# Pool's steady-state row gathers: a filler memset after each indirect DMA, and the SBUF buffer it writes

A Trainium2 kernel in raw Bass, reviewed for correctness before it was run.

## The reference

~~~python
import numpy as np
import jax
import jax.numpy as jnp
def _softmax(x, axis=-1):
    return jax.nn.softmax(x, axis=axis)
def _gelu(x):
    return jax.nn.gelu(x, approximate=True)
def _silu(x):
    return jax.nn.silu(x)
def _sigmoid(x):
    return jax.nn.sigmoid(x)
def _layernorm(x, axis=-1, eps=1e-05):
    m = jnp.mean(x, axis=axis, keepdims=True)
    v = jnp.var(x, axis=axis, keepdims=True)
    return (x - m) / jnp.sqrt(v + eps)
def _scatter_add(tgt, idx, src, axis=0):
    return tgt.at[idx].add(src)
def _segment_sum(src, seg, n):
    return jax.ops.segment_sum(src, seg, n)
kernel_name = 'mk_gps_d1_gnn_r8_47cd07'
def setup_inputs(seed: int=0):
    np.random.seed(seed)
    _w = jnp.asarray
    def _rec_inputs():
        import jax
        import jax.numpy as jnp
        _gk = jax.random.key(seed)
        x = -0.0003713 + 1 * jax.random.normal(jax.random.fold_in(_gk, 1), (6250, 256), jnp.float32)
        _s = jax.random.randint(jax.random.fold_in(_gk, 2), (50000,), 0, 6250, jnp.int32)
        _d = jax.random.randint(jax.random.fold_in(_gk, 3), (50000,), 0, 6250, jnp.int32)
        _loop = jnp.arange(6250, dtype=jnp.int32)
        src = jnp.concatenate([_s, _d, _loop])
        dst = jnp.concatenate([_d, _s, _loop])
        _o = jnp.argsort(dst, stable=True)
        src = src[_o]
        dst = dst[_o]
        edge_attr_256 = -8.16379e-05 + 0.999858 * jax.random.normal(jax.random.fold_in(_gk, 12), (106250, 256), jnp.float32)
        return (x, src, dst, edge_attr_256)
    x, src, dst, edge_attr_256 = _rec_inputs()
    def _L0_gnn_setup():
        import jax, jax.numpy as jnp
        import numpy as np
        N_SRC = 6250
        N_DST = 6250
        E = 50000
        D_IN = 256
        D_OUT = 256
        key = jax.random.key(seed)
        k1, k2, k3, k4, k5 = jax.random.split(key, 5)
        src_feats = jax.random.normal(k1, (N_SRC, D_IN), dtype=jnp.float32)
        edge_feats = jax.random.normal(k2, (E, D_IN), dtype=jnp.float32)
        src_idx = jax.random.randint(k3, (E,), 0, N_SRC, dtype=jnp.int32)
        dst_idx = jax.random.randint(k4, (E,), 0, N_DST, dtype=jnp.int32)
        fan_in, fan_out = (2 * D_IN, D_OUT)
        bound = np.sqrt(6.0 / (fan_in + fan_out))
        weights = jax.random.uniform(k5, (2 * D_IN, D_OUT), dtype=jnp.float32, minval=-bound, maxval=bound)
        h_bias = jnp.zeros((D_OUT,), dtype=jnp.float32)
        return {'src_feats': src_feats, 'edge_feats': edge_feats, 'src_idx': src_idx, 'dst_idx': dst_idx, 'weights': weights, 'h_bias': h_bias, 'num_dst': N_DST}
    _L0_gnn_all = _L0_gnn_setup()
    _L0_gnn_in = {k: v for k, v in _L0_gnn_all.items() if k in ('weights', 'h_bias')}
    del _L0_gnn_all
    def _L0_mix_setup():
        import jax, jax.numpy as jnp
        import numpy as np
        MIDC = 256
        HEADS = 8
        HEADC = MIDC // HEADS
        EPS = 1e-05
        def _ln(x, gamma, beta):
            mu = jnp.mean(x, axis=-1, keepdims=True)
            var = jnp.var(x, axis=-1, keepdims=True)
            return (x - mu) * jax.lax.rsqrt(var + EPS) * gamma + beta
        key = jax.random.key(seed)
        ks = jax.random.split(key, 8)
        B, HW, C = (8, 512, MIDC)
        s = 1.0 / np.sqrt(C)
        return {'x': jax.random.normal(ks[0], (B, HW, C), jnp.float32), 'w_qkv': jax.random.normal(ks[1], (C, 3 * C), jnp.float32) * s, 'b_qkv': jnp.zeros((3 * C,), jnp.float32), 'kln_g': jnp.ones((HEADC,), jnp.float32), 'kln_b': jnp.zeros((HEADC,), jnp.float32), 'vln_g': jnp.ones((HEADC,), jnp.float32), 'vln_b': jnp.zeros((HEADC,), jnp.float32), 'w1': jax.random.normal(ks[2], (C, C), jnp.float32) * s, 'b1': jnp.zeros((C,), jnp.float32), 'w2': jax.random.normal(ks[3], (C, C), jnp.float32) * s, 'b2': jnp.zeros((C,), jnp.float32)}
    _L0_mix_all = _L0_mix_setup()
    _L0_mix_in = {k: v for k, v in _L0_mix_all.items() if k in ('w_qkv', 'b_qkv', 'kln_g', 'kln_b', 'vln_g', 'vln_b', 'w1', 'b1', 'w2', 'b2')}
    del _L0_mix_all
    def _L0_ffn_setup():
        import math
        import jax, jax.numpy as jnp
        import numpy as np
        CAPACITY_FACTOR = 1.25
        TOP_K = 2
        LN_EPS = 1e-05
        def _layer_norm(x, gamma, beta):
            mu = jnp.mean(x, axis=-1, keepdims=True)
            var = jnp.var(x, axis=-1, keepdims=True)
            return (x - mu) * jax.lax.rsqrt(var + LN_EPS) * gamma + beta
        key = jax.random.key(seed)
        ks = jax.random.split(key, 4)
        B, S, D, F, E = (8, 512, 256, 512, 8)
        x = jax.random.normal(ks[0], (B, S, D), dtype=jnp.float32)
        Wr = jax.random.normal(ks[1], (D, E), dtype=jnp.float32) / np.sqrt(D)
        br = jnp.zeros((E,), jnp.float32)
        W1 = jax.random.normal(ks[2], (E, D, F), dtype=jnp.float32) / np.sqrt(D)
        b1 = jnp.zeros((E, F), jnp.float32)
        W2 = jax.random.normal(ks[3], (E, F, D), dtype=jnp.float32) / np.sqrt(F)
        b2 = jnp.zeros((E, D), jnp.float32)
        gamma = jnp.ones((D,), jnp.float32)
        beta = jnp.zeros((D,), jnp.float32)
        return {'x': x, 'Wr': Wr, 'br': br, 'W1': W1, 'b1': b1, 'W2': W2, 'b2': b2, 'gamma': gamma, 'beta': beta}
    _L0_ffn_all = _L0_ffn_setup()
    _L0_ffn_in = {k: v for k, v in _L0_ffn_all.items() if k in ('Wr', 'br', 'W1', 'b1', 'W2', 'b2', 'gamma', 'beta')}
    del _L0_ffn_all
    return {'x': x, 'src': src, 'dst': dst, 'edge_attr_256': edge_attr_256, 'L0_gnn_weights': _L0_gnn_in['weights'], 'L0_gnn_h_bias': _L0_gnn_in['h_bias'], 'L0_mix_w_qkv': _L0_mix_in['w_qkv'], 'L0_mix_b_qkv': _L0_mix_in['b_qkv'], 'L0_mix_kln_g': _L0_mix_in['kln_g'], 'L0_mix_kln_b': _L0_mix_in['kln_b'], 'L0_mix_vln_g': _L0_mix_in['vln_g'], 'L0_mix_vln_b': _L0_mix_in['vln_b'], 'L0_mix_w1': _L0_mix_in['w1'], 'L0_mix_b1': _L0_mix_in['b1'], 'L0_mix_w2': _L0_mix_in['w2'], 'L0_mix_b2': _L0_mix_in['b2'], 'L0_ffn_Wr': _L0_ffn_in['Wr'], 'L0_ffn_br': _L0_ffn_in['br'], 'L0_ffn_W1': _L0_ffn_in['W1'], 'L0_ffn_b1': _L0_ffn_in['b1'], 'L0_ffn_W2': _L0_ffn_in['W2'], 'L0_ffn_b2': _L0_ffn_in['b2'], 'L0_ffn_gamma': _L0_ffn_in['gamma'], 'L0_ffn_beta': _L0_ffn_in['beta']}
def reference(x, src, dst, edge_attr_256, L0_gnn_weights, L0_gnn_h_bias, L0_mix_w_qkv, L0_mix_b_qkv, L0_mix_kln_g, L0_mix_kln_b, L0_mix_vln_g, L0_mix_vln_b, L0_mix_w1, L0_mix_b1, L0_mix_w2, L0_mix_b2, L0_ffn_Wr, L0_ffn_br, L0_ffn_W1, L0_ffn_b1, L0_ffn_W2, L0_ffn_b2, L0_ffn_gamma, L0_ffn_beta):
    import jax
    import jax.numpy as jnp
    def _L0_gnn_ref(src_feats, edge_feats, src_idx, dst_idx, weights, h_bias, num_dst):
        import jax, jax.numpy as jnp
        import numpy as np
        N_SRC = 6250
        N_DST = 6250
        E = 50000
        D_IN = 256
        D_OUT = 256
        d = src_feats.shape[1]
        m = src_feats[src_idx] @ weights[:d] + edge_feats @ weights[d:]
        deg = jax.ops.segment_sum(jnp.ones((m.shape[0],), jnp.float32), dst_idx, num_segments=num_dst)
        norm = jnp.where(deg > 0, jax.lax.rsqrt(jnp.maximum(deg, 1.0)), 0.0)
        h = jax.ops.segment_sum(m * norm[dst_idx][:, None], dst_idx, num_segments=num_dst)
        return h + h_bias
    def _L0_mix_ref(x, w_qkv, b_qkv, kln_g, kln_b, vln_g, vln_b, w1, b1, w2, b2):
        import jax, jax.numpy as jnp
        import numpy as np
        MIDC = 256
        HEADS = 8
        HEADC = MIDC // HEADS
        EPS = 1e-05
        def _ln(x, gamma, beta):
            mu = jnp.mean(x, axis=-1, keepdims=True)
            var = jnp.var(x, axis=-1, keepdims=True)
            return (x - mu) * jax.lax.rsqrt(var + EPS) * gamma + beta
        B, HW, C = x.shape
        bias = x
        qkv = (x @ w_qkv + b_qkv).reshape(B, HW, HEADS, 3 * HEADC)
        qkv = qkv.transpose(0, 2, 1, 3)
        q, k, v = jnp.split(qkv, 3, axis=-1)
        k = _ln(k, kln_g, kln_b)
        v = _ln(v, vln_g, vln_b)
        kv = jnp.einsum('bhnd,bhne->bhde', k, v) / HW
        out = jnp.einsum('bhnd,bhde->bhne', q, kv)
        out = out.transpose(0, 2, 1, 3).reshape(B, HW, C)
        ret = out + bias
        h = jax.nn.gelu(ret @ w1 + b1, approximate=False)
        return h @ w2 + b2 + bias
    def _L0_ffn_ref(x, Wr, br, W1, b1, W2, b2, gamma, beta):
        import math
        import jax, jax.numpy as jnp
        import numpy as np
        CAPACITY_FACTOR = 1.25
        TOP_K = 2
        LN_EPS = 1e-05
        def _layer_norm(x, gamma, beta):
            mu = jnp.mean(x, axis=-1, keepdims=True)
            var = jnp.var(x, axis=-1, keepdims=True)
            return (x - mu) * jax.lax.rsqrt(var + LN_EPS) * gamma + beta
        B, S, D = x.shape
        E = Wr.shape[1]
        N = B * S
        K = TOP_K
        logits = jnp.mean(x, axis=1) @ Wr + br
        routing_weights = jax.nn.softmax(logits, axis=-1)
        capacity = float(math.ceil(N * CAPACITY_FACTOR / E))
        expected_loads = routing_weights.sum(axis=0) * (N / B)
        scale = jnp.where(expected_loads > capacity, capacity / expected_loads, 1.0)
        routing_weights = jax.nn.softmax(routing_weights * scale, axis=-1)
        rw_tok = jnp.broadcast_to(routing_weights[:, None, :], (B, S, E)).reshape(N, E)
        top_w, top_i = jax.lax.top_k(rw_tok, K)
        top_w = jax.nn.softmax(top_w, axis=-1)
        xf = x.reshape(N, D)
        h = jax.nn.gelu(jnp.einsum('nd,edf->enf', xf, W1) + b1[:, None, :], approximate=False)
        y = jnp.einsum('enf,efd->end', h, W2) + b2[:, None, :]
        w_dense = jnp.zeros((N, E), x.dtype).at[jnp.arange(N)[:, None], top_i].add(top_w)
        out = jnp.einsum('ne,end->nd', w_dense, y).reshape(B, S, D)
        out = _layer_norm(out + x, gamma, beta)
        return out
    xn = _layernorm(x, axis=-1)
    x = x + _L0_gnn_ref(xn, edge_attr_256, src, dst, L0_gnn_weights, L0_gnn_h_bias, 6250) + _L0_mix_ref(xn[None], L0_mix_w_qkv, L0_mix_b_qkv, L0_mix_kln_g, L0_mix_kln_b, L0_mix_vln_g, L0_mix_vln_b, L0_mix_w1, L0_mix_b1, L0_mix_w2, L0_mix_b2)[0]
    x = x + _L0_ffn_ref(_layernorm(x, axis=-1)[None], L0_ffn_Wr, L0_ffn_br, L0_ffn_W1, L0_ffn_b1, L0_ffn_W2, L0_ffn_b2, L0_ffn_gamma, L0_ffn_beta)[0]
    return x
_drawn_inputs = setup_inputs
def setup_inputs(seed=0):
    import zlib
    import numpy as np
    out = dict(_drawn_inputs(seed))
    spreads = {'L0_gnn_h_bias': (0.0, 0.1),
     'L0_mix_b_qkv': (0.0, 0.297),
     'L0_mix_kln_g': (1.0, 0.6),
     'L0_mix_kln_b': (0.0, 0.502),
     'L0_mix_vln_g': (1.0, 0.6),
     'L0_mix_vln_b': (0.0, 0.452),
     'L0_mix_b1': (0.0, 0.293),
     'L0_mix_b2': (0.0, 0.1),
     'L0_ffn_br': (0.0, 0.1),
     'L0_ffn_b1': (0.0, 0.634),
     'L0_ffn_b2': (0.0, 0.427),
     'L0_ffn_gamma': (1.0, 0.2),
     'L0_ffn_beta': (0.0, 0.271)}
    factors = {}
    for name, (base, spread) in spreads.items():
        noise = np.random.default_rng([zlib.crc32(name.encode()), seed]).standard_normal(out[name].shape)
        drawn = base * np.exp(spread * noise) if base else spread * noise
        out[name] = jnp.asarray(drawn.astype(out[name].dtype))
    for name, factor in factors.items():
        out[name] = (out[name] * factor).astype(out[name].dtype)
    return out
~~~

## The kernel before

This version passed the check below.

Parts that the change does not touch are left out, as marked.

~~~python
from contextlib import ExitStack
import concourse.bass as bass
from concourse import mybir
ALU = mybir.AluOpType
ACT = mybir.ActivationFunctionType
AX = mybir.AxisListType.X
F32 = mybir.dt.float32
F32R = mybir.dt.float32r
I32 = mybir.dt.int32
U32 = mybir.dt.uint32
ds = bass.ds
P = 128
N = 6250
D = 256
E = 106250
KC = D // P
TN = 125
NT = N // TN
CN = 2 * TN
NC = NT // 2
CW = 256
W = 32
ST = P // W
TS = 3
SE = P * TS
GT = ST * TS
GE = P * GT
FS = E // SE
FULL = FS * SE
FRESH = E - FULL
NS = FS + 1
NG = -(-NS // ST)
NQ = NG * TS
COLS = NS * TS
assert (NG - 1) * ST + 1 == NS
RS = 6
RC = 4
RN = RC * CN
PLANES = 2 * KC + 1
PASSES = NT
HEADS = 8
HC = D // HEADS
GR = 2 * HEADS
EX = 8
F = 512
FC = 2 * F // P
EPS = 1e-5
CAPACITY = float(-(-N * 5 // (4 * EX)))
BLK = 10
BLK_DVE = 2
RAW = RS
NB = NT // BLK
XN = 2
XC = 6
KV0 = 2
FOLD = KV0 + 2 * NT + 4
DONE = [min(NG, -(-(((c + 1) * CN * E) // (N * SE) + 4) // ST)) for c in range(NC)]
FIRST = -(-(FOLD + 10) // TS)
FIN = []
LAST = NC - 1
for c in range(LAST):
    FIN.append(max(DONE[c] + 2, FIN[-1] + 1 if c else 0, FIRST + 1 - (-6 * c // 5)))
MIX = []
for c in range(NC):
    MIX.append(max(TS * FIRST - 3 + TS * 6 * c // 5, TS * (FIN[c - XC] + 5) if c >= XC else 0))
STEPS = FIN[-1] + 4
assert MIX[0] >= FOLD + 7 and all(m <= TS * g - 3 for m, g in zip(MIX, FIN + [NG])) and len(set(MIX)) == NC
REFILLS = NC - RC + 1
EMPTIED = [min(sum(d + 1 <= g for d in DONE), REFILLS) for g in range(NG)]
assert len(set(DONE)) == NC and all(EMPTIED[g] >= min(sum(d <= g for d in DONE[:-1]) - 1, REFILLS) for g in range(NG))
assert DONE[LAST] == NG and DONE[LAST - 1] == NG - 2 and FIN[-1] == NG and FIN[-2] == NG - 3 and MIX[LAST] + 3 < TS * (NG - 1)
MASKED = 1.0e6
def wait_past(eng, semaphore, value):
    if not (isinstance(value, int) and value <= 0):
        eng.wait_ge(semaphore, value)
def gps_layer(nc, x, src_l, dst_l, edges, wgnn, hbias, wkv_l, wq_t, bkv_l, bq_l, kln_g, kln_b, vln_g, vln_b,
              w1, b1_l, w2, b2, wr, br, fw1, fb1_l, fw2, fb2, gamma, beta, out):
    ctx = ExitStack()
    with ctx:
        def alloc(stack):
            return lambda name, shape, dt=F32: stack.enter_context(nc.sbuf_tensor(name, shape, dt))
        def sem(name):
            return ctx.enter_context(nc.semaphore(name))
        table = nc.dram_tensor("xn_table", [N, D], F32, kind="Internal").ap()
        base_d = nc.dram_tensor("base_rows", [N, D], F32, kind="Internal").ap()
        xt_d = nc.dram_tensor("xt_cols", [NC, P, KC * CN], F32, kind="Internal").ap()
        sb = alloc(ctx)
        ident = sb("ident", [P, P])
        ones = sb("ones", [P, P])
        r2 = sb("r2", [TN, NT])
        nmr2 = sb("nmr2", [TN, NT])
        x2 = sb("x2", [TN, NT, D])
        half = sb("half", [TN, BLK])
        ok_i = sb("ok_i", [1, 1], I32)
        wr_sb = sb("wr_sb", [P, KC, EX])
        mean_c = sb("mean_c", [P, KC])
        mean_p = sb("mean_p", [P, KC, LAST])
        xle = sb("xle", [TN, 2, D])
        xte = sb("xte", [P, 2, KC, CN])
        rt = sb("rt", [1, 16, EX])
        rs = sb("rs", [1, 16])
        top_i = sb("top_i", [1, EX], U32)
        sums = ExitStack()
        sbs = alloc(sums)
        acc = sbs("acc", [P, PLANES, RN + W])
        edge_phase = ExitStack()
        sbe = alloc(edge_phase)
        ring = sbe("ring", [P, RS, ST, 2 * D])
        s32 = sbe("s32", [P, 3, GT, W])
        pair = sbe("pair", [P, ST, W])
        counts = sbe("counts", [P, 2, P], F32R)
        ones_r = sbe("ones_r", [P, P], F32R)
        iota = sbe("iota", [P, P])
        rel = sbe("rel", [P, COLS])
        src_sb = sbe("src_sb", [P, COLS], I32)
        idx = sbe("idx", [P, GT], I32)
        bwide = sbe("bwide", [P, NS])
        brow = sbe("brow", [1, NS], I32)
        okc = sbe("okc", [P, 8])
        nrm = sbe("nrm", [TN, 2])
        nrmc = sbe("nrmc", [P, 1])
        st6n = sbe("st6n", [TN, 2, 6])
        mvn = sbe("mvn", [TN, 2, 2])
        ven = sbe("ven", [TN, 2])
        sdn = sbe("sdn", [TN, 2])
        fl = sbe("fl", [P, 2 * D])
        fl_t = sbe("fl_t", [P, 4, P])
        wg = sbe("wg", [P, 4, D])
        lns = sbe("lns", [P, 4, HC])
        lncol = sbe("lncol", [P, 1])
        bq = sbe("bq", [P, KC])
        b1c = sbe("b1c", [P, KC])
        bm = sbe("bm", [P, KC])
        brows = sbe("brows", [TN, D])
        block_mask = sbe("block_mask", [P, P])
        kv_t = sbe("kv_t", [P, KC, P])
        xch = sbe("xch", [TN, XC, 2, D])
        xnr = sbe("xnr", [TN, XN, 2, D])
        xt = sbe("xt", [P, 2, KC, CN])
        st6 = sbe("st6", [TN, BLK, 6])
        mvs = sbe("mvs", [TN, 2, BLK, 2])
        ve = sbe("ve", [TN, 2, BLK])
        sdx = sbe("sdx", [TN, 2, BLK])
        st6g = sbe("st6g", [P, RAW * ST, 6])
        mvg = sbe("mvg", [P, RAW * ST, 2])
        veg = sbe("veg", [P, RAW * ST])
        sdg = sbe("sdg", [P, RAW * ST])
        rg = sbe("rg", [P, RAW * ST])
        nmrg = sbe("nmrg", [P, RAW * ST])
        r1 = sbe("r1", [TN, NT])
        nmr1 = sbe("nmr1", [TN, NT])
        tab_in = sbe("tab_in", [1, 3])
        zcol0 = sbe("zcol0", [P, 1])
        wq_sb = sbe("wq_sb", [P, KC, D])
        w1_sb = sbe("w1_sb", [P, KC, D])
        p_sb = sbe("p_sb", [P, KC, D])
        kv_part = ExitStack()
        sbk = alloc(kv_part)
        ksum = sbk("ksum", [TN, 2 * D])
        wstage = sbk("wstage", [P, KC, 2 * D])
        bkv = sbk("bkv", [TN, 2 * D])
        xc = sbk("xc", [TN, 2 * D])
        kvn = sbk("kvn", [TN, 2, 2 * D])
        lnst = sbk("lnst", [TN, 4, GR])
        hrows = sbk("hrows", [TN, D])
        iota_i = sbk("iota_i", [P, P], I32)
        wmean = sbk("wmean", [P, KC * GR])
        kv_part.close()
        mix_part = ExitStack()
        sbm = alloc(mix_part)
        w2_sb = sbm("w2_sb", [P, KC, D])
        hm = sbm("hm", [P, KC, CN])
        mix_part.close()
        edge_phase.close()
        sums.close()
        sbx = alloc(ctx)
        xtl = sbx("xtl", [P, 2, KC, CN])
        fw1_st = sbx("fw1_st", [P, 2, KC, F])
        fw2_st = sbx("fw2_st", [P, 2, FC // 2, D])
        fw1_hi = sbx("fw1_hi", [P, KC, 2 * F], F32R)
        fw1_lo = sbx("fw1_lo", [P, KC, 2 * F], F32R)
        fw2_hi = sbx("fw2_hi", [P, FC, D], F32R)
        fw2_lo = sbx("fw2_lo", [P, FC, D], F32R)
        fb1c = sbx("fb1c", [P, FC])
        fb2r = sbx("fb2r", [1, 2, D])
        grow = sbx("grow", [TN, D])
        berow = sbx("berow", [TN, D])
        b2w = sbx("b2w", [TN, D])
        wts = sbx("wts", [P, 2])
        xl = sbx("xl", [TN, 2, 2, D])
        xf_hi = sbx("xf_hi", [P, KC, CW], F32R)
        xf_lo = sbx("xf_lo", [P, KC, CW], F32R)
        h32 = sbx("h32", [P, FC, CW])
        h_hi = sbx("h_hi", [P, 2, FC, CW], F32R)
        h_lo = sbx("h_lo", [P, 2, FC, CW], F32R)
        xlb = sbx("xlb", [TN, 2, 2, D])
        xb = sbx("xb", [TN, 2, 2, D])
        o_sb = sbx("o_sb", [TN, 2, 2, D])
        res = sbx("res", [TN, 2, 2, D])
        st6x = sbx("st6x", [TN, 2, 6])
        mvx = sbx("mvx", [TN, 2, 2])
        vex = sbx("vex", [TN, 2, 2])
        nmx = sbx("nmx", [TN, 2, 2])
        rx = sbx("rx", [TN, 2, 2])
        bnx = sbx("bnx", [TN, 2, 2])
        bank = [ctx.enter_context(nc.psum_tensor(f"bank{b}", [P, 512], F32)) for b in range(2)]
        ps_t = ctx.enter_context(nc.psum_tensor("ps_t", [P, 1024], F32))
        bank += [ps_t[:, 0:512], ps_t[:, 512:1024]]
        bank += [ctx.enter_context(nc.psum_tensor(f"bank{b}", [P, 512], F32)) for b in range(4, 8)]
        ps_seg = [bank[0], bank[1]]
        ps_y, ps_f, ps_xt, ps_kv, ps_acc = bank[3:8]
        DEG = P
        sum_row = kvn[0:1, :, :].rearrange("p a (b d) -> p (a b) d", d=D)
        x_all = x2
        floor = fl[0:1, 0:NS]
        laps = kvn[:, :, :].rearrange("p a d -> p (a d)")[0:1, 0:2 * NS].rearrange("p (a s) -> p a s", a=2)
        planes = ps_t[:, 0:PLANES * P].rearrange("p (c n) -> p c n", c=PLANES)
        ring_flat = ring[:, :, :, :].rearrange("p r s d -> p (r s d)")
        dst_i = wg[:, :, :].rearrange("p c n -> p (c n)")[:, 0:COLS].bitcast(I32)
        rel_tmp = wstage[:, :, :].rearrange("p c n -> p (c n)")[:, 0:COLS]
        rel_s = rel[:, :].rearrange("p (s k) -> p s k", k=TS)
        ge32 = ring_flat[:, 0:GT * D].rearrange("p (k d) -> p k d", d=D)
        gx32 = ring_flat[:, GT * D:2 * GT * D].rearrange("p (k d) -> p k d", d=D)
        ghot = ring_flat[:, 2 * GT * D:2 * GT * D + GT * P].rearrange("p (k n) -> p k n", n=P)
        def wide(ap, n, m):
            return ap.unsqueeze(2).broadcast_to([ap.shape[0], n, m])
        s_dst, s_src, s_wkv, s_par = (sem(f"s_{n}") for n in ("dst", "src", "wkv", "par"))
        s_w2, s_rw, s_fb = s_wkv, s_src, s_par
        W2, ROUTER, FFN_ROWS = 16 * 2 + 16, 16 + 32, 16 * 11 + 16 * 6
        s_load = [sem(f"s_load{b}") for b in range(NB)]
        s_x = s_load
        s_st, s_mv, s_vx0, s_sx0, s_rc0, s_r1, s_xn, s_xnp, s_tab, s_zero = (sem(f"s_{n}") for n in (
            "st", "mv", "vx0", "sx0", "rc0", "r1", "xn", "xnp", "tab", "zero"))
        s_gst, s_gmv, s_gve, s_gsd, s_grc, s_gr, s_raw = (sem(f"s_{n}") for n in ("gst", "gmv", "gve", "gsd", "grc", "gr", "raw"))
        s_id, s_const, s_iota, s_mask, s_d, s_dp, s_rel, s_wprep, s_ok, s_lap = (sem(f"s_{n}") for n in (
            "id", "const", "iota", "mask", "d", "dp", "rel", "wprep", "ok", "lap"))
        s_tile, s_part, s_mean, s_lne, s_ltr, s_lxe = s_gve, s_gsd, s_grc, s_gr, s_iota, s_lap
        TILE, PART, MEAN, LNE, LTR, LXE = 2, 2, 2, 2, 2, N // RN + 1
        s_lte, LTE = s_tab, 32 * NB
        s_e, s_gat = ([sem(f"s_{n}{u}") for u in range(RS)] for n in ("e", "gat"))
        s_hot, s_pr, s_cnt, s_seg, s_fl, s_tp, s_acc = (sem(f"s_{n}") for n in ("hot", "pr", "cnt", "seg", "fl", "tp", "acc"))
        s_xm = [sem(f"s_xm{u}") for u in range(XN)]
        s_row = [sem(f"s_row{u}") for u in range(XC)]
        s_xt, s_xev, s_kvp, s_xc, s_sq, s_ve, s_sd, s_kd, s_kvn, s_ks, s_kva = (
            sem(f"s_{n}") for n in ("xt", "xev", "kvp", "xc", "sq", "ve", "sd", "kd", "kvn", "ks", "kva"))
        s_c, s_cp, s_cs = (sem(f"s_{n}") for n in ("c", "cp", "cs"))
        s_hp, s_hg, s_mp, s_b1, s_bs = (sem(f"s_{n}") for n in ("hp", "hg", "mp", "b1", "bs"))
        s_sums, s_br = (sem(f"s_{n}") for n in ("sums", "br"))
        s_ge, s_gi, s_gg, s_gv, s_gp, s_pa, s_pp, s_pv, s_carry = (sem(f"s_{n}") for n in (
            "ge", "gi", "gg", "gv", "gp", "pa", "pp", "pv", "carry"))
        s_prj, s_park, s_emp, s_spill, s_deg, s_pn, s_ps, s_sqd, s_nrm, s_x2, s_fs, s_fv, s_sdn, s_nrm2, s_r2, s_ne, s_tr, s_xe = (sem(f"s_{n}") for n in (
            "prj", "park", "emp", "spill", "deg", "pn", "ps", "sqd", "nrm", "x2", "fs", "fv", "sdn", "nrm2", "r2", "ne", "tr", "xe"))
        s_te = [sem(f"s_te{u}") for u in range(2)]
        s_rd, s_rp, s_ra, s_rm, s_top = (sem(f"s_{n}") for n in ("rd", "rp", "ra", "rm", "top"))
        s_fw1, s_fw2 = s_load[0:2], s_load[2:4]
        FW = 32 + 16
        s_b2w, s_w1h, s_w1l, s_w2s, s_w2h, s_w2l, s_bp = (sem(f"s_{n}") for n in (
            "b2w", "w1h", "w1l", "w2s", "w2h", "w2l", "bp"))
        s_xl2, s_xlb, s_xb, s_g2, s_od, s_rn, s_res, s_out = ([sem(f"s_{n}{u}") for u in range(2)] for n in (
            "xl2", "xlb", "xb", "g2", "od", "rn", "res", "out"))
        s_tl = [sem(f"s_tl{u}") for u in range(2)]
        s_xfh, s_xfl, s_g1, s_gel, s_hh, s_hl, s_xs, s_vx, s_rx, s_bnx, s_rg = (sem(f"s_{n}") for n in (
            "xfh", "xfl", "g1", "gel", "hh", "hl", "xs", "vx", "rx", "bnx", "rg"))
        block = ctx.enter_context(nc.Block())
        TABLE_DONE = 32 * NB
        def strips(t):
            return range(ST) if t < NG - 1 else range(1)
        def column(t, j, i):
            return (t * ST + j) * TS + i
        def arrived(q):
            u = q % RS
            return 16 * sum(len(strips(p // TS)) for p in range(u, q + 1, RS))
# ... lines 273 to 302 left out
        PER_PASS = (NG - 1) * GT + TS
        GE_PASS = 16 * (NG - 1) + 32
# ... lines 305 to 331 left out
        def _(sp):
            by_node = lambda a: a.rearrange("(p t) d -> p t d", t=NT)
            sp.dma_start(src_sb[:, :], src_l).then_inc(s_src, 16)
            sp.dma_start(dst_i, dst_l).then_inc(s_dst, 16)
            for b in range(NB):
                for a, z in ((0, 112), (112, TN)):
                    sp.dma_start(x_all[a:z, b * BLK:(b + 1) * BLK, :], by_node(x)[a:z, b * BLK:(b + 1) * BLK, :]).then_inc(s_x[b], 16)
            for b in range(NB):
                sp.wait_ge(s_xn, (BLK - BLK_DVE) * (b + 1))
                sp.wait_ge(s_xnp, BLK_DVE * (b + 1))
                for a, z in ((0, 112), (112, TN)):
                    sp.dma_start(by_node(table)[a:z, b * BLK:(b + 1) * BLK, :], x_all[a:z, b * BLK:(b + 1) * BLK, :]).then_inc(s_tab, 16)
            def edge_load(q):
                t, i = divmod(q, TS)
                u = q % RS
                wait_past(sp, s_seg, q - RS + 1)
                if t < NG - 1:
                    rows = edges[t * GE:(t + 1) * GE, :].rearrange("(j p k) d -> p j k d", p=P, k=TS)[:, :, i, :]
                    sp.dma_start(ring[:, u, :, D:2 * D], rows).then_inc(s_e[u], 16)
                else:
                    rows = edges[FULL + i:E:TS, :]
                    sp.dma_start(ring[0:rows.shape[0], u, 0, D:2 * D], rows).then_inc(s_e[u], 16)
            def mix_load(c):
                pair = lambda a: a[c * CN:(c + 1) * CN, :].rearrange("(t p) d -> p t d", p=TN)
                if c >= XN:
                    sp.wait_ge(s_xt, NT + c - XN + 1)
                    sp.wait_ge(s_b1, 2 * (c - XN) + 1)
                sp.dma_start(xnr[:, c % XN, :, :], pair(table)).then_inc(s_xm[c % XN], 16)
                if c >= XC:
                    sp.wait_ge(s_row[xslot(c)], stored(c - XC))
                    sp.wait_ge(s_x2, c - XC + 1)
                sp.dma_start(xch[:, xslot(c), :, :], pair(x)).then_inc(s_row[xslot(c)], 16)
            for q in range(RAW):
                edge_load(q)
            ok = verdict(sp)
            sp.dma_start(wstage[:, :, :], wkv_l.rearrange("(c p) d -> p c d", p=P)).then_inc(s_wkv, 16)
            sp.dma_start(bkv[:, :], bkv_l.partition_broadcast(TN)).then_inc(s_wkv, 16)
            for j, row in enumerate((kln_g, vln_g, kln_b, vln_b)):
                sp.dma_start(lns[:, j, :], row.partition_broadcast(P)).then_inc(s_par, 16)
            sp.dma_start(wg[:, :, :], wgnn.rearrange("(c p) d -> p c d", p=P)).then_inc(s_par, 16)
            sp.dma_start(wq_sb[:, :, :], wq_t.rearrange("(c p) d -> p c d", p=P)).then_inc(s_par, 16)
            sp.dma_start(bq[:, :], bq_l).then_inc(s_par, 16)
            sp.dma_start(w1_sb[:, :, :], w1.rearrange("(c p) d -> p c d", p=P)).then_inc(s_par, 16)
            sp.dma_start(b1c[:, :], b1_l).then_inc(s_par, 16)
            sp.dma_start(brows[:, :], b2.partition_broadcast(TN)).then_inc(s_par, 16)
            sp.dma_start(hrows[:, :], hbias.partition_broadcast(TN)).then_inc(s_par, 16)
            sp.dma_start(wr_sb[:, :, :], wr.rearrange("(c p) e -> p c e", p=P)).then_inc(s_rw, 16)
            sp.dma_start(rt[0:1, 0, :], br.partition_broadcast(1)).then_inc(s_rw, 16)
            sp.wait_ge(s_tab, TABLE_DONE)
            for q in range(TS * STEPS):
                if RAW <= q < NQ:
                    edge_load(q)
                if q == FOLD:
                    sp.wait_ge(s_kva, NT)
                    sp.dma_start(w2_sb[:, :, :], w2.rearrange("(c p) d -> p c d", p=P)).then_inc(s_w2, 16)
                if mix_at(q, 0) is not None:
                    mix_load(mix_at(q, 0))
            def group(it, k, g, width):
                sp.wait_ge(s_gp, it + 1)
                if width == GT:
                    sp.dma_start(ge32[:, :, :].rearrange("p (j i) d -> p j (i d)", i=TS),
                                 edges[ds(g * GE, GE), :].rearrange("(j p i) d -> p j (i d)", p=P, i=TS)).then_inc(s_ge, 16)
                else:
                    whole = FRESH // TS
                    sp.dma_start(ge32[0:whole, 0:TS, :].rearrange("p i d -> p (i d)"),
                                 edges[FULL:FULL + whole * TS, :].rearrange("(p i) d -> p (i d)", i=TS)).then_inc(s_ge, 16)
                    sp.dma_start(ge32[whole:whole + 1, 0:FRESH - whole * TS, :], edges[FULL + whole * TS:E, :].unsqueeze(0)).then_inc(s_ge, 16)
            def again(n):
                c = n - NC
                sp.wait_ge(s_x2, n)
                sp.wait_ge(s_row[xslot(n)], stored(n) - 16)
                sp.dma_start(xch[:, xslot(n), :, :], base_d[c * CN:(c + 1) * CN, :].rearrange("(t p) d -> p t d", p=TN)).then_inc(s_row[xslot(n)], 16)
                if n == 2 * NC - 1:
                    for c in range(NC):
                        sp.wait_ge(s_row[xslot(c)], stored(NC + c))
                    for u in range(2):
                        sp.wait_ge(s_te[u], 16 * len(range(u, 2 * LAST, 2)))
            general(sp, ok, group, after=again)
            sp.wait_ge(s_sums, 1)
            def fetch_turned(c):
                if c < LAST:
                    sp.wait_ge(s_te[c % 2], 16 * (c // 2 + 1))
                else:
                    sp.wait_ge(s_lte, LTE + 16)
                wait_past(sp, s_xfl, c - 1)
                sp.dma_start(xtl[:, c % 2, :, :], xt_d[c, :, :].rearrange("p (o n) -> p o n", o=KC)).then_inc(s_tl[c % 2], 16)
            fetch_turned(0)
            for c in range(NC - XC, NC):
                sp.wait_ge(s_row[xslot(c)], stored(c))
            for u in range(2):
                sp.wait_ge(s_te[u], 16 * len(range(u, LAST, 2)))
            fetch_turned(1)
            sp.wait_ge(s_top, 1)
            chosen = [sp.value_load(top_i[0:1, j:j + 1], min_val=0, max_val=EX - 1) for j in range(2)]
            for j, e in enumerate(chosen):
                sp.dma_start(fw1_st[:, j, :, :], fw1[ds(e, 1), :, :].rearrange("e (c p) f -> p (e c) f", p=P)).then_inc(s_fw1[j], 16)
            for j, e in enumerate(chosen):
                sp.dma_start(fb1c[:, j * (FC // 2):(j + 1) * (FC // 2)],
                             fb1_l[ds(e, 1), :, :].rearrange("e p f -> p (e f)")).then_inc(s_fb, 16)
                sp.dma_start(fb2r[0:1, j, :], fb2[ds(e, 1), :]).then_inc(s_fb, 16)
            for j, e in enumerate(chosen):
                sp.dma_start(fw2_st[:, j, :, :], fw2[ds(e, 1), :, :].rearrange("e (f p) d -> p (e f) d", p=P)).then_inc(s_fw2[j], 16)
            sp.dma_start(grow[:, :], gamma.partition_broadcast(TN)).then_inc(s_fb, 16)
            sp.dma_start(berow[:, :], beta.partition_broadcast(TN)).then_inc(s_fb, 16)
            def store(c):
                rows = out[c * CN:(c + 1) * CN, :].rearrange("(t p) d -> p t d", p=TN)
                sp.wait_ge(s_res[c % 2], c // 2 + 1)
                sp.dma_start(rows, res[:, c % 2, :, :]).then_inc(s_out[c % 2], 16)
            fetch_turned(2)
            for c in range(NC):
                if c + 3 < NC:
                    fetch_turned(c + 3)
                store(c)
            sp.wait_ge(s_out[0], 16 * (NC - NC // 2))
            sp.wait_ge(s_out[1], 16 * (NC // 2))
        @block.gpsimd
        def _(pool):
            pool.memset(ident[:, :], 0.0).then_inc(s_id, 1)
            pool.memset(zcol0[:, :], 0.0).then_inc(s_const, 1)
            pool.memset(ones[:, :], 1.0).then_inc(s_const, 1)
            pool.wait_ge(s_id, 1)
            pool.affine_select(out=ident[:, :], in_=ident[:, :], compare_op=ALU.not_equal, fill=1.0, base=0,
                               pattern=[[-1, P]], channel_multiplier=1).then_inc(s_id, 1)
            pool.memset(ones_r[:, :].bitcast(F32), 1.0).then_inc(s_const, 1)
            pool.memset(half[:, :], -0.5).then_inc(s_const, 1)
            pool.memset(tab_in[:, :], 1.0).then_inc(s_const, 1)
            pool.iota(iota_i[:, :], [[1, P]], base=0, channel_multiplier=0).then_inc(s_iota, 1)
            pool.memset(block_mask[:, :], 0.0).then_inc(s_mask, 1)
            pool.wait_ge(s_mask, 1)
            for j in range(P // HC):
                pool.memset(block_mask[j * HC:(j + 1) * HC, j * HC:(j + 1) * HC], 1.0 / N).then_inc(s_mask, 1)
            pool.wait_ge(s_mask, 1 + P // HC)
            pool.memset(xt[:, :, :, :], 0.0).then_inc(s_const, 1)
            edges_of = [0] + [min(ST * d, NS) for d in DONE[:-1]] + [NS]
            for c in range(NC):
                pool.memset(floor[0:1, edges_of[c]:edges_of[c + 1]], float(CN * c)).then_inc(s_const, 1)
            def gather(to, index, done, rows=table):
                pool.indirect_dma_start(
                    out=to, out_offset=None, in_=rows,
                    in_offset=bass.IndirectOffsetOnAxis(ap=index, axis=0),
                ).then_inc(done, 16)
            pool.wait_ge(s_src, 16)
            for q in range(RAW):
                t, i = divmod(q, TS)
                for j in range(ST):
                    c = column(t, j, i)
                    gather(ring[:, q, j, 0:D], src_sb[:, c:c + 1], s_gat[q], x)
            ok = verdict(pool)
            pool.wait_ge(s_tab, TABLE_DONE)
            for q in range(RAW, NQ):
                t, i = divmod(q, TS)
                wait_past(pool, s_seg, q - RS + 1)
                for j in strips(t):
                    c = column(t, j, i)
                    gather(ring[:, q % RS, j, 0:D], src_sb[:, c:c + 1], s_gat[q % RS])
            def group(it, k, g, width):
                pool.wait_ge(s_gp, it + 1)
                pool.sem_inc(s_carry, 1)
                pool.tensor_copy(idx[:, 0:width], src_sb[:, ds(g * GT, width)]).then_inc(s_gi, 1)
                pool.wait_ge(s_gi, it + 1)
                pool.sem_inc(s_carry, 1)
                for c in range(width):
                    gather(gx32[:, c, :], idx[:, c:c + 1], s_gg)
            def end(k):
                pool.wait_ge(s_gp, (k + 1) * NG + 1)
                pool.sem_inc(s_carry, 1)
                pool.inc_swdge_sem([s_gg], [16 * PER_PASS], mode="sub")
            general(pool, ok, group, end=end)
            pool.wait_ge(s_sums, 1)
            pool.wait_ge(s_top, 1)
            pool.wait_ge(s_b2w, 1)
            pool.wait_ge(s_fb, FFN_ROWS)
            def residual(c, u, i):
                pool.wait_ge(s_xl2[u], i * 2 + 2)
                wait_past(pool, s_od[u], i)
                pool.tensor_tensor(xlb[:, u, :, :], xl[:, u, :, :], b2w[:, :].unsqueeze(1).broadcast_to([TN, 2, D]),
                                   ALU.add).then_inc(s_xlb[u], 1)
            def step(c, u, i):
                if not (isinstance(c, int) and c + 1 >= NC):
                    residual(c + 1, 1 - u, i + u)
                wait_past(pool, s_res[u], i)
                pool.tensor_tensor(xb[:, u, :, :], x2[:, ds(c * 2, 2), :], berow[:, :].unsqueeze(1).broadcast_to([TN, 2, D]),
                                   ALU.add).then_inc(s_xb[u], 1)
                pool.wait_ge(s_vx, c * 2 + 2)
                wait_past(pool, s_bnx, c)
                pool.tensor_tensor(rx[:, u, :], vex[:, u, :], half[:, 0:2], ALU.pow).then_inc(s_rx, 1)
                pool.wait_ge(s_rx, c + 1)
                pool.tensor_tensor(bnx[:, u, :], nmx[:, u, :], rx[:, u, :], ALU.mult).then_inc(s_bnx, 1)
            residual(0, 0, 0)
            chunks(pool, step)
        @block.scalar
        def _(act):
            def copy(o, i):
                return nc.scalar.activation(o, i, ACT.Copy)
            def empty(a, z):
                return copy(acc[:, :, a:z], zcol0[:, :].unsqueeze(2).broadcast_to([P, PLANES, z - a]))
            act.wait_ge(s_const, 1)
            empty(0, RN + W).then_inc(s_zero, 1)
            act.wait_ge(s_const, 6 + NC)
            nc.scalar.activation(tab_in[:, 1:2], tab_in[:, 0:1], ACT.Sqrt)
            def block_roots(b):
                act.wait_ge(s_vx0, b + 1)
                nc.scalar.activation(sdx[:, b % 2, :], ve[:, b % 2, :], ACT.Sqrt).then_inc(s_sx0, 1)
            block_roots(0)
            for b in range(NB):
                act.wait_ge(s_r1, b + 1)
                for j in range(BLK - BLK_DVE):
                    t = b * BLK + j
                    if j == BLK - BLK_DVE - 1 and b + 1 < NB:
                        block_roots(b + 1)
                    nc.scalar.activation(x_all[:, t, :], x_all[:, t, :], ACT.Identity, bias=nmr1[:, t:t + 1],
                                         scale=r1[:, t:t + 1]).then_inc(s_xn, 1)
            for h in range(2):
                tiles = slice(h * RAW * ST // 2, (h + 1) * RAW * ST // 2)
                act.wait_ge(s_gve, h + 1)
                nc.scalar.activation(sdg[:, tiles], veg[:, tiles], ACT.Sqrt).then_inc(s_gsd, 1)
                act.wait_ge(s_gr, h + 1)
                for k in range(tiles.start, tiles.stop):
                    q, j = divmod(k, ST)
                    nc.scalar.activation(ring[:, q, j, 0:D], ring[:, q, j, 0:D], ACT.Identity, bias=nmrg[:, k:k + 1],
                                         scale=rg[:, k:k + 1]).then_inc(s_raw, 1)
            ok = verdict(act)
            def evict(t):
                act.wait_ge(s_seg, TS * (t + 1))
                wait_past(act, s_tp, t)
                copy(fl[:, :], ps_seg[t % 2][:, :]).then_inc(s_fl, 1)
            def degree_roots(c):
                act.wait_ge(s_nrm, 2 * c + 1)
                nc.scalar.activation(nrm[:, :], nrm[:, :], ACT.Sqrt).then_inc(s_sqd, 1)
            def park(c):
                act.wait_ge(s_prj, c + 1)
                act.wait_ge(s_nrm, 2 * c + 2)
                act.wait_ge(s_xt, 2 * c + 2)
                if c == 0:
                    act.wait_ge(s_tab, TABLE_DONE)
                for j in range(2):
                    parked = nc.scalar.activation(x2[:, 2 * c + j, :], ps_f[0:TN, j * D:(j + 1) * D], ACT.Copy, scale=nrm[:, j:j + 1])
                parked.then_inc(s_park, 1)
            def refill(c):
                act.wait_ge(s_prj, c + 1)
                empty(ring_columns(c), ring_columns(c) + CN).then_inc(s_emp, 1)
            def turned(n, width):
                act.wait_ge(s_xt, n + 1)
                if n < NT + 2:
                    wait_past(act, s_kvp, n - 1)
                else:
                    act.wait_ge(s_hp, n - NT - 1)
                copy(xt[:, n % 2, :, 0:width], ps_xt[:, 0:KC * width].rearrange("p (c n) -> p c n", c=KC)).then_inc(s_xev, 1)
            def squares(n):
                act.wait_ge(s_xc, n + 1)
                wait_past(act, s_kva, n - 1)
                nc.scalar.activation(kvn[:, n % 2, :], xc[:, :], ACT.Square).then_inc(s_sq, 1)
            def deviations(n):
                act.wait_ge(s_ve, n + 1)
                nc.scalar.activation(lnst[:, 2, :], lnst[:, 1, :], ACT.Sqrt).then_inc(s_sd, 1)
            def mix_weights():
                nc.scalar.activation(tab_in[:, 2:3], tab_in[:, 0:1], ACT.Gelu)
            def gelus(c):
                act.wait_ge(s_hp, c + 1)
                wait_past(act, s_mp, c)
                for f in range(KC):
                    gelu = nc.scalar.activation(hm[:, f, :], ps_kv[:, f * CW:f * CW + CN], ACT.Gelu, bias=bm[:, f:f + 1])
                gelu.then_inc(s_hg, 1)
            def store_base(c):
                act.wait_ge(s_bs, c + 1)
                act.dma_start(base_d[c * CN:(c + 1) * CN, :].rearrange("(t p) d -> p t d", p=TN),
                              xch[:, xslot(c), :, :]).then_inc(s_row[xslot(c)], 16)
            def row_roots(n):
                act.wait_ge(s_fv, n + 1)
                nc.scalar.activation(sdn[:, :], ven[:, :], ACT.Sqrt).then_inc(s_sdn, 1)
            def rows_normed(c):
                for j in range(2):
                    normed = nc.scalar.activation(xle[:, j, :], x2[:, 2 * c + j, :], ACT.Identity, bias=nmr2[:, 2 * c + j:2 * c + j + 1],
                                                  scale=r2[:, 2 * c + j:2 * c + j + 1])
                return normed
            def norm_rows(n):
                act.wait_ge(s_r2, n + 1 + n // LAST)
                wait_past(act, s_tr, n)
                rows_normed(n % LAST).then_inc(s_ne, 1)
            def norm_last():
                act.wait_ge(s_r2, NC)
                act.wait_ge(s_tr, LAST)
                rows_normed(LAST).then_inc(s_lne, 1)
            def keep_last():
                u = LAST % 2
                act.wait_ge(s_ltr, LTR + 1)
                act.wait_ge(s_te[u], 16 * len(range(u, LAST, 2)))
                copy(xte[:, u, :, :], ps_xt[:, 0:KC * CN].rearrange("p (c n) -> p c n", c=KC)).then_inc(s_lxe, 1)
                act.wait_ge(s_lxe, LXE + 1)
                act.dma_start(xt_d[LAST, :, :].rearrange("p (o n) -> p o n", o=KC), xte[:, u, :, :]).then_inc(s_lte, 16)
            def keep_turned(n):
                c = n % LAST
                act.wait_ge(s_tr, n + 1)
                wait_past(act, s_te[n % 2], 16 * (n // 2))
                for o in range(KC):
                    kept = nc.scalar.activation(xte[:, n % 2, o, :], ps_xt[:, o * CN:(o + 1) * CN], ACT.Copy, accum_out=mean_p[:, o, c:c + 1])
                kept.then_inc(s_xe, 1)
                act.wait_ge(s_xe, n + 1)
                act.dma_start(xt_d[c, :, :].rearrange("p (o n) -> p o n", o=KC), xte[:, n % 2, :, :]).then_inc(s_te[n % 2], 16)
            for q in range(TS * STEPS):
                t, i = divmod(q, TS)
                if i == 0 and 1 <= t <= NG:
                    evict(t - 1)
                if i == 0 and t == NG:
                    park(LAST - 1)
                if i == 1 and done_at(t, 1) is not None:
                    degree_roots(done_at(t, 1))
                if i == 2 and done_at(t, 1) is not None and t < NG - 1:
                    park(done_at(t, 1))
                    if done_at(t, 1) < REFILLS:
                        refill(done_at(t, 1))
# ... lines 643 to 1445 left out
_ARGS = (("x", "x"), ("src_l", None), ("dst_l", None), ("edges", "edge_attr_256"), ("wgnn", "L0_gnn_weights"),
# ... lines 1447 to 1451 left out
def kernel(**inputs):
# ... lines 1453 to 1472 left out
    for name, source in _ARGS:
        a = np.ascontiguousarray(laid[name] if source is None else np.asarray(inputs[source]))
        arrays[name] = a
        args.append(nc.dram_tensor(name, a.shape, mybir.dt.from_np(a.dtype), kind="ExternalInput").ap())
    out = nc.dram_tensor("out", (N, D), F32, kind="ExternalOutput").ap()
# ... lines 1478 to 1481 left out
~~~

## The change

The change spaces out the indirect row gathers that Pool issues for the edge phase, so that their descriptors reach the DMA engines at a steadier pace. After each gather Pool clears a dedicated scratch buffer `spacer` of 420 fp32 columns, which occupies the engine for a short, fixed time. Nothing reads the buffer, so the kernel's arithmetic and its semaphore protocol are meant to stay as they were.

~~~diff
--- before.py
+++ after.py
@@ -113,8 +113,9 @@
         iota = sbe("iota", [P, P])
         rel = sbe("rel", [P, COLS])
         src_sb = sbe("src_sb", [P, COLS], I32)
         idx = sbe("idx", [P, GT], I32)
+        spacer = sbe("spacer", [P, 420])
         bwide = sbe("bwide", [P, NS])
         brow = sbe("brow", [1, NS], I32)
         okc = sbe("okc", [P, 8])
         nrm = sbe("nrm", [TN, 2])
@@ -483,8 +484,9 @@
                 wait_past(pool, s_seg, q - RS + 1)
                 for j in strips(t):
                     c = column(t, j, i)
                     gather(ring[:, q % RS, j, 0:D], src_sb[:, c:c + 1], s_gat[q % RS])
+                    pool.memset(spacer[:, :], 0.0)
             def group(it, k, g, width):
                 pool.wait_ge(s_gp, it + 1)
                 pool.sem_inc(s_carry, 1)
                 pool.tensor_copy(idx[:, 0:width], src_sb[:, ds(g * GT, width)]).then_inc(s_gi, 1)
~~~

## The check

The check is the build for the chip, then a run in the instruction-level simulator with its race detector on. The run must end, and the outputs must be finite and agree with the reference within bounds. The ways it can end:

A. it passes
B. a data race: two accesses to the same memory (SBUF, PSUM or DRAM) that nothing orders, a PSUM bank conflict among them
C. a semaphore race: a wait that different increments can meet, or an increment or clear that is not ordered with a wait and can change what the wait sees
D. deadlock or hang: instructions wait on each other for ever, whether the build finds the cycle, the simulator stops, or the run times out
E. NaN or inf turns up in an output or on the way
F. wrong values: finite, but they differ from the reference by more than the check allows
G. a read of memory that was never written or still holds another tile's data, or an access out of bounds
H. the build refuses the kernel: no space, an operand or instruction that the hardware rules do not allow, or a check of the builder such as low-precision accumulation
I. the chip stops the program with an error

## The review, before the run

**Ordering of the spacer writes (highest risk).** `pool.memset(spacer[:, :], 0.0)` writes the same 128 x 420 words on every trip, with no `then_inc` and no wait on an earlier memset.

- The loop covers q from 6 to 209. Groups 2 to 68 give 67 x 3 x 4 = 804 gathers, and the last group gives 3, so there are 807 overlapping writes.
- `wait_past(pool, s_seg, q - RS + 1)` follows PE progress on ring slots. PE depends on gather completions, and a gather's DMA semaphore does not report that a Pool memset has finished. Within one q, up to four memsets have no wait between them at all.
- Elsewhere the kernel does not rely on Pool program order for overlapping writes. `block_mask` is cleared with `.then_inc(s_mask, 1)`, and `pool.wait_ge(s_mask, 1)` precedes the smaller memsets over it. ACT's two dummy activations into `tab_in` likewise use separate columns of it.
- The Trainium skill's GPSIMD Engine Reference says consecutive Pool instructions are not a barrier between Q7 cores. Each core rewrites its own partitions here and the value is always zero, so silicon would be harmless. A detector that asks for a completion edge would still report write against write.

**Reuse of the spacer's bytes.** `spacer` belongs to `edge_phase`, and the `sbx` tensors later reuse that region.

- From the start of `acc`, ignoring padding: `acc` is 20640 bytes, `ring` reaches 69792, `src_sb` ends at 83608 and `idx` at 83656. `spacer` is therefore about 83656 to 85336.
- In `sbx`, `h_hi` starts near 74696, and its second half spans about 82888 to 91080. `h_hi[:, 1]` lands on `spacer`.
- The last memset comes after the last gather and signals nobody. Pool then runs `pool.wait_ge(s_sums, 1)` and `pool.wait_ge(s_top, 1)`, which make Pool wait but publish nothing.
- The first visible later increment on the normal path is `s_xlb` in `residual(0, 0, 0)`. Whether the chunk 1 write of `h_hi` follows that increment depends on code left out. This is a second possible unordered write pair, even if same-engine writes are accepted.

**Shifted layout.** Tensors after `idx` move by about 1680 bytes, so `xch`, `xnr`, `xt` and `fl_t` meet other parts of the FFN buffers.
- SP waits on `s_row` for the last six chunks before it issues the FFN weight and row loads.
- Pool's FFN work waits on `s_fb`, and the hidden activations need those weights. Late `xch` traffic is therefore ordered before reuse.
- `xtl`, the weight stages and `fw*_hi/lo` lie over `acc` and `ring`, which do not move.

**Space.** Persistent tensors take about 59.6 KB. The widest edge-phase point was about 142.2 KB and becomes 143.9 KB. The total is about 203.5 KB plus padding, against about 213 KB usable. It fits.

**Semaphores.** No increment or wait was added or removed. `arrived(q)`, `s_gat`, `s_seg` and the SWDGE subtraction in `end` keep their counts. Safe.

**Deadlock.** The memset waits on nothing, so Pool only gets slower. Ring slots still recycle through `s_seg`. Safe.

**Uninitialised reads and numerics.** `spacer` is never read. Gather indices, ring destinations and arithmetic are unchanged. Safe if FFN writes follow the clears.

**Operand legality.** An fp32 SBUF memset over 128 partitions matches the other Pool memsets. Safe.

The least trusted place is the new memset: a repeated, unsignalled write to one buffer whose bytes are later reused. A pass needs the detector to accept in-order Pool writes and the hidden FFN schedule to put a Pool increment before `h_hi[:, 1]` is written. The visible code closes neither point.

Chances: A 38%, B 54%, C 1%, D 1%, E 1%, F 1%, G 1%, H 2%, I 1%.

Forecast: B.

## The result

The version failed with a data race.

~~~text
RaceCondition: Single-core race (core 0)
WRITE(spacer) without proper synchronization with prior op WRITE(spacer) which is Pool instruction #70, but this WRITE is only synchronized with Pool instructions through #44.
Prior Instruction I-1122 :  PL Memset out=[dt.float32@spacer_set:[[420, 128], [1, 420]]] mode=Const constant=0 
Current Instruction I-1126 :  PL Memset out=[dt.float32@spacer_set:[[420, 128], [1, 420]]] mode=Const constant=0 
~~~

## The repair

A later version passed the same check. Against the failing version:

~~~diff
--- before.py
+++ after.py
@@ -232,18 +232,19 @@
         s_x = s_load
         s_st, s_mv, s_vx0, s_sx0, s_rc0, s_r1, s_xn, s_xnp, s_tab, s_zero = (sem(f"s_{n}") for n in (
             "st", "mv", "vx0", "sx0", "rc0", "r1", "xn", "xnp", "tab", "zero"))
         s_gst, s_gmv, s_gve, s_gsd, s_grc, s_gr, s_raw = (sem(f"s_{n}") for n in ("gst", "gmv", "gve", "gsd", "grc", "gr", "raw"))
         s_id, s_const, s_iota, s_mask, s_d, s_dp, s_rel, s_wprep, s_ok, s_lap = (sem(f"s_{n}") for n in (
             "id", "const", "iota", "mask", "d", "dp", "rel", "wprep", "ok", "lap"))
         s_tile, s_part, s_mean, s_lne, s_ltr, s_lxe = s_gve, s_gsd, s_grc, s_gr, s_iota, s_lap
         TILE, PART, MEAN, LNE, LTR, LXE = 2, 2, 2, 2, 2, N // RN + 1
         s_lte, LTE = s_tab, 32 * NB
+        s_space, SPACED = s_mask, 1 + P // HC
         s_e, s_gat = ([sem(f"s_{n}{u}") for u in range(RS)] for n in ("e", "gat"))
         s_hot, s_pr, s_cnt, s_seg, s_fl, s_tp, s_acc = (sem(f"s_{n}") for n in ("hot", "pr", "cnt", "seg", "fl", "tp", "acc"))
         s_xm = [sem(f"s_xm{u}") for u in range(XN)]
         s_row = [sem(f"s_row{u}") for u in range(XC)]
         s_xt, s_xev, s_kvp, s_xc, s_sq, s_ve, s_sd, s_kd, s_kvn, s_ks, s_kva = (
             sem(f"s_{n}") for n in ("xt", "xev", "kvp", "xc", "sq", "ve", "sd", "kd", "kvn", "ks", "kva"))
         s_c, s_cp, s_cs = (sem(f"s_{n}") for n in ("c", "cp", "cs"))
         s_hp, s_hg, s_mp, s_b1, s_bs = (sem(f"s_{n}") for n in ("hp", "hg", "mp", "b1", "bs"))
         s_sums, s_br = (sem(f"s_{n}") for n in ("sums", "br"))
@@ -473,25 +474,29 @@
                 ).then_inc(done, 16)
             pool.wait_ge(s_src, 16)
             for q in range(RAW):
                 t, i = divmod(q, TS)
                 for j in range(ST):
                     c = column(t, j, i)
                     gather(ring[:, q, j, 0:D], src_sb[:, c:c + 1], s_gat[q], x)
             ok = verdict(pool)
             pool.wait_ge(s_tab, TABLE_DONE)
+            spaced = 0
             for q in range(RAW, NQ):
                 t, i = divmod(q, TS)
                 wait_past(pool, s_seg, q - RS + 1)
                 for j in strips(t):
                     c = column(t, j, i)
                     gather(ring[:, q % RS, j, 0:D], src_sb[:, c:c + 1], s_gat[q % RS])
-                    pool.memset(spacer[:, :], 0.0)
+                    if spaced:
+                        pool.wait_ge(s_space, SPACED + spaced)
+                    pool.memset(spacer[:, :], 0.0).then_inc(s_space, 1)
+                    spaced += 1
             def group(it, k, g, width):
                 pool.wait_ge(s_gp, it + 1)
                 pool.sem_inc(s_carry, 1)
                 pool.tensor_copy(idx[:, 0:width], src_sb[:, ds(g * GT, width)]).then_inc(s_gi, 1)
                 pool.wait_ge(s_gi, it + 1)
                 pool.sem_inc(s_carry, 1)
                 for c in range(width):
                     gather(gx32[:, c, :], idx[:, c:c + 1], s_gg)
             def end(k):
~~~

## Which parts matter

Each of these was run through the same check:

- only the part of the repair at lines 241 to 241 (from `s_e, s_gat = ([sem(f"s_{n}{u}") for u in range(RS)] for n in ("e", "ga`) of the failing version: failed with a data race, as before
- only the part of the repair at lines 482 to 482 (from `for q in range(RAW, NQ):`) of the failing version: failed with a data race, as before
- the repair without its part at lines 488 to 488 (from `pool.memset(spacer[:, :], 0.0)`) of the failing version: failed with a data race, as before

## Why

The fault is one line in Pool's steady-state gather loop: `pool.memset(spacer[:, :], 0.0)`. Each trip writes the same 128 x 420 fp32 words. The memset has no `then_inc`, and no wait on an earlier memset stands before the next one.

**How often.** NS is 277, NG is 70 and NQ is 210, so `for q in range(RAW, NQ)` runs q from 6 to 209. Groups 2 to 68 give 67 x 3 x 4 = 804 trips of the inner loop. The last group gives 3, which makes 807 writes to one buffer.

**Why nothing orders them.**
- Inside one q, only the next `gather(...)` lies between two memsets. Its `then_inc(done, 16)` reports that the gather's data has landed, not that a memset has finished.
- Between two values of q stands `wait_past(pool, s_seg, q - RS + 1)`. It is tied to the release of a ring slot, and the memset raises no semaphore that could feed it.

**The message.** Both the prior and the current instruction are a Memset over `spacer_set`, Pool writing after Pool. The later one is synchronized with Pool instructions only through #44, and the earlier one is #70. The detector therefore does not take Pool's program order as proof that an earlier write has completed.

The visible code has a path that would make earlier Pool work known to Pool. The setup memsets raise `s_const`, ACT waits for `6 + NC`, ACT then raises `s_xn`, SP waits on `s_xn` before the table stores that raise `s_tab`, and Pool waits for `s_tab`. That path ends before the first spacer memset. Whether #44 is where it ends is not counted here.

**The repair.** The part at line 488 puts `.then_inc(s_space, 1)` on each memset and `pool.wait_ge(s_space, SPACED + spaced)` before every one but the first.
- `s_space` is `s_mask`, which five earlier `block_mask` memsets (1 + 4) raised to 5. Pool itself waits for that 5 during setup.
- SPACED is 5. After n spacer memsets, the next waits for 5 + n, a value reached only when all n have finished. The last increment leaves the semaphore at 812.

This is a real completion edge between every two consecutive writes, so it cures the race rather than hiding it.

The part at line 241 defines `s_space` and `SPACED`, and the part at line 482 sets `spaced = 0`. Either one alone still fails with a data race, and so does the repair without line 488. Line 488 is therefore necessary to this repair. The other two only supply names that it uses; line 488 without them was not run. The allocation of `spacer`, and the shift of the buffers after it, were not changed by the repair.

The version before the change passed without the memset, so dropping the filler is also a known good state.

**Not settled.**
- Which two trips are I-1122 and I-1126.
- Whether a semaphore of its own would do as well as the reused `s_mask` (not run).
- Whether the `if spaced:` guard is needed. The first wait would ask for 5, which is already reached (not run).
- What orders the last memset before the bytes of `spacer` are used again by the `sbx` tensors. The repair adds no visible wait for the value 812, yet it passed.

## On a chip

For the reported pair most likely only the checker objects: every memset writes zero over the same words and no visible line reads `spacer`. The Trainium skill's GPSIMD Engine Reference says each core serves its own 16 partitions and goes on to its share of the next instruction after its share of the last, so two memsets would not even meet from different cores. This rests on the code and that page; no run on a chip is shown.

## The review in hindsight

The forecast B was right, and the first item of the review named both the buffer and the pair. The deciding step was "with no `then_inc` and no wait on an earlier memset", followed by the point that `s_seg` and the gather semaphores do not report that a memset has finished.

The comparison with `block_mask` was the strongest evidence. The review still left 38% for A, and it called the detector's view of in-order Pool writes open: "A pass needs the detector to accept in-order Pool writes". More code spoke to that. `pool.wait_ge(s_id, 1)` stands between the memset of `ident` and Pool's own `affine_select` over it, and `pool.wait_ge(s_mask, 1 + P // HC)` is a further wait of Pool on its own increments. A kernel that passed and waits on itself for overlapping writes is good reason to expect a completion edge to be required.

The second suspicion, the reuse of the spacer's bytes by `h_hi`, was rightly marked as depending on code left out. It was not what the tool reported first. The repaired version passed without any visible wait for the last memset, so that suspicion is not borne out there. The arithmetic of 807 writes holds.

## What to carry to other kernels

When a filler or dummy instruction is added to a loop, treat its scratch output as a real buffer: the second trip writes over the first, and in this check program order on Pool did not order the two. Give the write its own increment and wait for it before the next write, and count any earlier increments of a reused semaphore into the threshold. A semaphore raised by a neighbouring DMA reports that DMA's data and does not by itself report that the filler has finished.
